# A change to a kernel

A Trainium2 kernel in raw Bass for eight cores. Each change is traced through the code before it is run; then its result is given, and at the end why.

## The inputs

The reference program's inputs, by name, type and shape, before any split over the cores:

~~~text
L0_attn_x: float32 [4, 2048, 2048]
L0_attn_w_qkv: float32 [2048, 6144]
L0_attn_w_g: float32 [2048, 2048]
L0_attn_w_proj: float32 [2048, 2048]
L0_attn_gn_weight: float32 [2048]
L0_attn_gn_bias: float32 [2048]
L0_ffn_simple_bias: float32 [2048]
L0_ffn_w_down: float32 [32, 2048]
L0_ffn_w_up: float32 [2048, 32]
L0_ffn_w_router: float32 [3, 2048]
L0_ffn_ln1_scale: float32 [2048]
L0_ffn_ln1_bias: float32 [2048]
L0_ffn_wq: float32 [2048, 2048]
L0_ffn_wk: float32 [2048, 2048]
L0_ffn_wv: float32 [2048, 2048]
L0_ffn_wo: float32 [2048, 2048]
L0_ffn_ln2_scale: float32 [2048]
L0_ffn_ln2_bias: float32 [2048]
L0_ffn_w_ff1: float32 [8192, 2048]
L0_ffn_w_ff2: float32 [2048, 8192]
~~~

## The kernel

This version passes the check below. Parts that the changes do not touch are left out, as marked.

~~~python
import numpy as np
import ml_dtypes
from contextlib import ExitStack
import concourse.bass as bass
import concourse.mybir as mybir
from concourse import bacc
from concourse.bass_utils import run_bass_kernel_spmd
F32 = mybir.dt.float32
BF16 = mybir.dt.bfloat16
I32 = mybir.dt.int32
U32 = mybir.dt.uint32
AF = mybir.ActivationFunctionType
ALU = mybir.AluOpType
AX = mybir.AxisListType
P = 128
BFDT = ml_dtypes.bfloat16
C = 2048
# ... lines 18 to 24 stand in the diff
U_F1, U_F2, U_WD, U_N = 160, 224, 288, 289
F_VEC, F_IOTA, F_EYE, F_ONE, F_KCOL, F_B, F_EPS, F_EPS1, F_TINY, F_N = \
    0, 96, 608, 736, 864, 880, 881, 882, 883, 884
GNW, GNB, LN1S, LN1B, LN2S, LN2B = range(6)
# ... lines 29 to 32 left out
class Role:
    def __init__(self, left, own, parts):
        self.L, self.OT = left, own
        self.TT = left + own
        self.OWN, self.TK = own * P, self.TT * P
        self.own_ch, self.all_ch = chunks(self.OWN), chunks(self.TK)
        self.ranges = []
        t0 = 0
        for n in parts:
            self.ranges.append((t0, n, t0 * P, n * P))
            t0 += n
        self.NR = len(parts)
        self.range_of = [r for r, (t, n, _, _) in enumerate(self.ranges) for _ in range(n)]
# ... lines 46 to 52 left out
    def plan_s0(self):
        L, TT = self.L, self.TT
        it = []
        def v(p, t):
            it.append(("V", p, t))
            if 1 <= t <= L:
                it.append(("S", p, t - 1))
        nv = 0
        for t in range(TT):
            it.append(("T", t))
# ... lines 63 to 65 left out
            else:
                if 1 <= t <= L:
                    it.append(("K", 0, t - 1))
# ... lines 69 to 74 left out
        for p in range(1, 4):
            for t in range(L):
                it.append(("K", p, t))
# ... lines 78 to 83 left out
    def plan_pieces(self):
# ... lines 85 to 91 left out
        nt = len(own_ch)
# ... lines 93 to 114 left out
        step = 1 if self.L else 2
        for st in range(self.OT):
# ... lines 117 to 127 left out
    def plan_ffn(self):
# ... lines 129 to 161 left out
        for h in range(H):
            big = [x for x in ph[h + 1] if x[0] in ("FK", "FV")]
            T = 4 * len(big)
# ... lines 165 to 171 left out
    def plan_units(self):
        L, TT = self.L, self.TT
        un, self.umap = [], {}
# ... lines 175 to 197 left out
        for ct in range(CT):
# ... lines 199 to 228 left out
        for ct in range(CT):
            add(("WO", ct), U_WO + ct, s[k % 8], ("wo", (ct, self.NR - 1)))
            k += 1
        for q in range(4):
            for i in range(16):
                add(("F1", q * 16 + i), U_F1 + q * 16 + i, s[k % 8], ("f1", (q * 16 + i, self.NR - 1)))
                k += 1
            for ct in range(CT):
                add(("F2", q, ct), U_F2 + q * 16 + ct, s[k % 8], ("f2", (q, ct, self.NR - 1)))
                k += 1
        self.units = un
        def after(m):
            u = max(self.umap[x[:2]] for x in self.pieces[:m + 1] if x[0] in ("K", "Q", "G"))
            return u + 8
        ex = {}
        ex.setdefault(after(self.pidx[("R1",)]), []).append(("wup",))
        for st in range(self.OT):
# ... lines 246 to 248 left out
            ex.setdefault(after(m), []).append(("slot", st))
        self.extra = ex
        f1 = [(f, r) for r in range(self.NR) for f in range(4)]
        f1 += [(f, r) for f in range(4, 16) for r in range(self.NR)]
        self.ff = [("F1", f, r) for f, r in f1]
        for q in range(4):
            if q:
                self.ff += [("F1", f, r) for f in range(q * 16, q * 16 + 16) for r in range(self.NR)]
# ... lines 257 to 262 stand in the diff
        self.full, self.known = False, {}
        self.now = {}
    def up(self, sem, key, n=1):
        self.now[sem] = self.now.get(sem, 0) + n
        self.known[sem, key] = self.now[sem]
        return n
    def at(self, sem, key):
        return self.known[sem, key] if self.full else 1
# ... lines 271 to 277 left out
class Mem:
    def __init__(self, nc, tag):
        self.nc, self.tag, self.top = nc, tag, 16512
        self.peak = 0
    def new(self, name, shape, dtype):
        n = 1
        for s in shape[1:]:
            n *= s
        b = n * (2 if dtype == BF16 else 4)
        b = (b + 31) // 32 * 32
        t = self.nc.alloc_sbuf_tensor_at(self.tag + name, list(shape), dtype, offset=self.top)
        self.top += b
        self.peak = max(self.peak, self.top)
        assert self.top <= 229344, (name, self.top)
        return t
class Bufs:
    def __init__(self, nc, r, tag, ps):
        m = Mem(nc, tag)
        L, OT, TT, OWN, TK = r.L, r.OT, r.TT, r.OWN, r.TK
        self.ps = ps
        self.cf = m.new("cf", [P, F_N], F32)
# ... lines 299 to 309 left out
        self.m2 = m.new("m2", [P, 2, 16], BF16)
# ... lines 311 to 313 left out
        self.sb6 = m.new("sb6", [P, 4, 8], F32)
        self.idf = m.new("idf", [P, OT], F32)
        self.val = m.new("val", [P, OT], F32)
# ... lines 317 to 325 stand in the diff
        rtop = m.top
# ... lines 327 to 333 stand in the diff
        z1 = m.top
        self.v = m.new("v", [P, OT, C], BF16)
        z2 = m.top
        self.yn = m.new("yn", [P, CT, OWN], BF16)
        z3 = m.top
        m.top = z2
        self.xb = [m.new(f"xb{i}", [P, C], F32) for i in range(3)]
        m.top = z3
# ... lines 342 to 350 left out
        self.xt = [m.new(f"xt{i}", [P, C], BF16) for i in range(2)]
        end = m.top
        m.top = xt
        self.w0 = m.new("w0", [P, C], F32)
        m.top = end
        self.wr = m.new("wr", [P, 2, C], F32)
        m.top = z3b
        self.kb = [m.new(f"kb{i}", [P, OWN], BF16) for i in range(2)]
        self.qb = [m.new(f"qb{i}", [P, OWN], BF16) for i in range(2)]
# ... lines 360 to 363 left out
        self.st = [m.new(f"st{i}", [P, P], BF16) for i in range(2)]
# ... lines 365 to 367 left out
        self.tab = [m.new(f"tab{1 - i}", [P, 4, OWN], BF16) for i in range(2)][::-1]
        m.top = z3
        self.posb = m.new("posb", [P, OWN], F32)
        z3d = m.top
        self.lrm = m.new("lrm", [P, OWN], BF16)
        self.wup = m.new("wup", [P, C], BF16)
        self.rsb = m.new("rsb", [P, OWN], F32)
        gap = m.top
        self.mkr = m.new("mkr", [P, OWN], BF16)
        assert m.top <= zs
        m.top = zs
# ... lines 379 to 384 left out
        self.m1 = m.new("m1", [P, P], BF16)
        self.xg = [m.new(f"xg{i}", [P, C], BF16) for i in range(2)]
        m.top = z1
        self.stg = m.new("stg", [P, C], F32)
        m.top = z1
        self.xs = m.new("xs", [P, CT, OWN], BF16)
        m.top = zs
        self.z = [m.new(f"z{i}", [P, 512], BF16) for i in range(2)]
        self.g = [m.new(f"g{i}", [P, 512], BF16) for i in range(2)]
        m.top = gap
        self.sx = m.new("sx", [P, 512], BF16)
        self.so = [m.new(f"so{i}", [P, 512], BF16) for i in range(1)]
        assert m.top <= zs
        m.top = z3e
        self.so += [m.new(f"so{i}", [P, 512], BF16) for i in range(1, 3)]
        self.xp = [m.new(f"xp{i}", [P, 512], F32) for i in range(3)]
        self.xnp = [m.new(f"xnp{i}", [P, 512], BF16) for i in range(3)]
        self.yo = [m.new(f"yo{i}", [P, 512], F32) for i in range(3)]
        m.top = z2
        self.q = m.new("q", [P, H, OWN], BF16)
        m.top = z1
# ... lines 406 to 408 left out
        self.fk = [m.new(f"fk{i}", [P, TK], BF16) for i in range(2)]
        self.c = [m.new(f"c{i}", [P, OWN], F32) for i in range(2)]
        assert m.top <= z2
# ... lines 412 to 416 left out
        if L:
            assert m.top <= z2
# ... lines 419 to 422 left out
        m.top = x0
        self.x2 = m.new("x2", [P, CT, OWN], F32)
        assert m.top <= z2
        m.top = z2
        self.x2n = m.new("x2n", [P, CT, OWN], BF16)
        m.top = z3
        self.h = m.new("h", [P, 16, OWN], BF16)
        m.top = z3 + 4 * OWN * 2
        self.xr = [m.new(f"xr{i}", [P, OWN], BF16) for i in range(3)]
        self.xc = [m.new(f"xc{i}", [P, W], BF16) for i in range(3)]
        self.xq = [m.new(f"xq{i}", [P, W], BF16) for i in range(3)]
        self.ms = m.new("ms", [P, OWN], F32)
        self.rv = m.new("rv", [P, OWN], F32)
# ... lines 436 to 445 stand in the diff
        self.r, self.b, self.d, self.s, self.c = r, b, d, s, c
    def slot(self, key):
        return self.r.units[self.r.umap[key]][1]
    def wsem(self, key):
        return "w%d" % self.slot(key)
    def fvec(self, k, ct):
        return self.b.cf[:, F_VEC + k * CT + ct:F_VEC + k * CT + ct + 1]
    def fcol(self, k):
        return self.b.cf[:, k:k + 1]
    def bf(self, bank):
        return self.b.ps[bank][:].bitcast(BF16)
    def freed(self, m):
        kind = self.r.pieces[m][0]
        if kind in ("K", "Q"):
            return "pfd", m
        if kind in ("G", "MK", "RR", "PB", "PR"):
# ... lines 462 to 465 left out
    def pe_s0(self, pe):
        r, b, s, c = self.r, self.b, self.s, self.c
        eye = b.cb[:, B_EYE:B_EYE + P]
        pe.wait_ge(s["cst"], c.at("cst", 1))
        pe.wait_ge(s["pz"], c.at("pz", 7))
        for x in r.s0:
            kind, t = x[0], x[-1]
            if kind == "T":
# ... lines 474 to 476 left out
                for k in range(8):
                    i = pe.transpose(self.bf(6)[:, k * P:(k + 1) * P],
                                     b.xt[t % 2][:, k * P:(k + 1) * P], eye)
# ... lines 480 to 482 left out
                for k in range(8):
                    i = pe.transpose(self.bf(7)[:, k * P:(k + 1) * P],
                                     b.xt[t % 2][:, (k + 8) * P:(k + 9) * P], eye)
# ... lines 486 to 556 left out
    def dve_group(self, dve, n):
        r, b, s, c = self.r, self.b, self.s, self.c
        kind, p, t = r.groups[n]
        ps = b.ps[n % 4]
        dve.wait_ge(s["g"], c.at("g", n))
        if kind == "K":
# ... lines 563 to 570 left out
            dve.tensor_tensor(b.tl[0][:], ps[:], cos, op=ALU.mult).then_inc(s["dve"], c.up("dve", ("dk", (n, 0))))
            dve.tensor_tensor(b.tl[1][:].rearrange(half, two=2, e=64),
                              ps[:].rearrange(half, two=2, e=64)[:, :, ::-1, :],
                              sin.rearrange(half, two=2, e=64),
                              op=ALU.mult).then_inc(s["dve"], c.up("dve", ("dk", (n, 1))))
# ... lines 576 to 581 left out
        dve.tensor_reduce(red, ps3, axis=AX.X, op=ALU.add).then_inc(s["dve"], c.up("dve", ("dk", (n, 0))))
# ... lines 583 to 591 left out
        dve.scalar_tensor_tensor(dst.rearrange("p (h e) -> p h e", e=P),
                                 red.unsqueeze(2).broadcast_to([P, 4, P]), -1.0 / P, ps3,
                                 op0=ALU.mult, op1=ALU.add).then_inc(s["ge"], c.up("ge", n))
# ... lines 595 to 603 left out
    def dve_s0(self, dve):
# ... lines 605 to 609 left out
        nt = seq.index(("T", r.TT - 1)) + 1
# ... lines 611 to 620 left out
        for x in seq[:nt]:
            if x[0] == "T":
                t = x[1]
                dve.wait_ge(s["rs"], c.at("rs", t))
                dve.tensor_scalar(b.nm[:, t:t + 1], b.mv[:, t, 0:1], b.rs[:, t:t + 1], -1.0,
                                  op0=ALU.mult, op1=ALU.mult).then_inc(s["nm"], c.up("nm", t))
# ... lines 627 to 629 left out
                dve.tensor_copy(b.xn[:, 8:16, t * P:(t + 1) * P],
                                self.bf(7).rearrange("p (a n) -> p a n", n=P)
                                ).then_inc(s["td"], c.up("td", t))
            elif x[0] != "S":
# ... lines 634 to 636 left out
        dve.tensor_tensor(b.lv[:], b.rs[:], b.rs[:], op=ALU.mult).then_inc(s["rp0"], c.up("rp0", 2))
        first, k = n, 0
        while n < len(r.groups):
# ... lines 640 to 649 left out
        while k < 2 * r.OT:
# ... lines 651 to 653 left out
        m0, m1, m2 = b.mk[:, 0, :], b.mk[:, 1, :], b.mk[:, 2, :]
        ta, tb, tc = b.mt[:, 0, :], b.mt[:, 1, :], b.mt[:, 2, :]
        dve.wait_ge(s["rt"], c.at("rt", 2 * r.OT - 1))
        dve.tensor_scalar(ta, d1, 0.0, None, op0=ALU.is_ge).then_inc(s["dve"], c.up("dve", ("dm", 0)))
        dve.tensor_scalar(tb, d2, 0.0, None, op0=ALU.is_ge).then_inc(s["dve"], c.up("dve", ("dm", 1)))
        dve.tensor_tensor(tc, d2, d1, op=ALU.is_ge).then_inc(s["dve"], c.up("dve", ("dm", 2)))
        dve.wait_ge(s["dve"], c.at("dve", ("dm", 2)))
        dve.tensor_tensor(m0, ta, tb, op=ALU.mult).then_inc(s["dve"], c.up("dve", ("dm", 3)))
        dve.wait_ge(s["dve"], c.at("dve", ("dm", 3)))
        dve.tensor_tensor(ta, m0, tc, op=ALU.mult).then_inc(s["dve"], c.up("dve", ("dm", 4)))
# ... lines 664 to 672 stand in the diff
        for (t0, nt, _, _) in r.ranges:
            dve.memset(b.mt[:, 0, t0:t0 + 1], 0.0).then_inc(s["dve"], c.up("dve", ("dm", k)))
            k += 1
            for o in range(t0 + 1, t0 + nt):
                dve.wait_ge(s["dve"], c.at("dve", ("dm", k - 1)))
                dve.tensor_tensor(b.mt[:, 0, o:o + 1], b.mt[:, 0, o - 1:o], m2[:, o - 1:o],
                                  op=ALU.add).then_inc(s["dve"], c.up("dve", ("dm", k)))
                k += 1
        dve.wait_ge(s["dve"], c.at("dve", ("dm", k - 1)))
        for i, (t0, nt, _, _) in enumerate(r.ranges):
            e = t0 + nt - 1
            dve.tensor_tensor(b.ml[:, i:i + 1], b.mt[:, 0, e:e + 1], m2[:, e:e + 1],
                              op=ALU.add).then_inc(s["dve"], c.up("dve", ("dm", k)))
            k += 1
        dve.tensor_copy(b.m2[:, 1, 0:r.OT], b.mt[:, 0, :]).then_inc(s["dve"], c.up("dve", ("dm", "end")))
# ... lines 688 to 700 left out
    def sp_s0(self, sp):
        r, b, d, s, c = self.r, self.b, self.d, self.s, self.c
        xa = d["x_all"].rearrange("(t p) c -> t p c", p=P)
        rows = d["xn_rows"].rearrange("(t p) c -> t p c", p=P)
        for t in range(3):
            if t == 1:
                sp.dma_start(out=b.cf[:], in_=d["cf"]).then_inc(s["cst"], c.up("cst", 0, 16))
# ... lines 708 to 721 left out
        if r.L:
            while nk < 3:
# ... lines 724 to 743 left out
        sp.dma_start(out=b.w0[:], in_=d["wr"][0:1, :].partition_broadcast(P)
                     ).then_inc(s["wr"], c.up("wr", 2, 16))
# ... lines 746 to 757 left out
    def pe_s1(self, pe):
        r, b, s, c = self.r, self.b, self.s, self.c
        eye = b.cb[:, B_EYE:B_EYE + P]
# ... lines 761 to 766 left out
        for m, x in enumerate(r.pieces):
# ... lines 768 to 781 left out
            elif kind == "R1":
                pe.wait_ge(s["dve"], c.at("dve", ("dm", "end")))
# ... lines 784 to 788 left out
            elif kind == "R2":
                t0, nt, _, _ = r.ranges[x[1]]
                pe.wait_ge(s["dve"], c.at("dve", ("d6", 3)))
                for j in range(nt):
                    pe.wait_ge(s["oh"], c.at("oh", t0 + j))
# ... lines 794 to 798 left out
            elif kind in ("PB", "PR", "RR"):
                if kind == "RR":
                    t0, nt = r.all_ch[x[1]][0] // P, r.all_ch[x[1]][1] // P
                else:
                    t0, nt, _, _ = r.ranges[x[1]]
# ... lines 804 to 836 left out
    def pe_scores(self, pe, a, eye):
        r, b, s, c = self.r, self.b, self.s, self.c
        h, cc = divmod(a, r.NCH)
        ps, col = b.ps[3 + a % 2], cc * 256
        kb, qb = b.kb[h % 2], b.qb[h % 2]
        pe.wait_ge(s["rot"], c.at("rot", r.pidx[("Q", h, col // 512)]))
# ... lines 843 to 854 left out
    def pe_values(self, pe, a):
        r, b, s, c = self.r, self.b, self.s, self.c
        h, cc = divmod(a, r.NCH)
        y, col = b.ps[5 + a % 2], cc * 256
# ... lines 859 to 946 left out
    def dve_s1(self, dve):
# ... lines 948 to 950 left out
        for m, x in enumerate(r.pieces):
# ... lines 952 to 955 left out
            if m in r.at_sc:
# ... lines 957 to 962 left out
                dve.tensor_tensor(b.sc[a % 2][:], b.ps[3 + a % 2][:, 0:384], mask,
                                  op=ALU.mult).then_inc(s["mk"], c.up("mk", a))
# ... lines 965 to 973 left out
            if m in r.at_e2:
# ... lines 975 to 977 left out
                dve.tensor_tensor(b.yn[:, h, cc * 256:cc * 256 + 256], b.ps[5 + a % 2][:, 0:256],
                                  b.ln[a % 2][:], op=ALU.mult).then_inc(s["yn"], c.up("yn", a))
# ... lines 980 to 992 left out
            elif kind == "R1":
                dve.wait_ge(s["pc"], c.at("pc", m))
                dve.wait_ge(s["dve"], c.at("dve", ("dm", "end")))
                dve.tensor_scalar(b.nreg[:, 0:r.NR], ps[:, 32:32 + r.NR], 1.0, None,
                                  op0=ALU.max).then_inc(s["dve"], c.up("dve", ("nr", 0)))
                dve.scalar_tensor_tensor(b.slc[:], ps[:, 0:r.OT], 1.0e4, b.mk[:, 2, :], op0=ALU.add,
                                         op1=ALU.mult).then_inc(s["pfx"], c.up("pfx", m))
# ... lines 1000 to 1027 left out
    def dve_ahead(self, dve, m):
        r, b, s, c = self.r, self.b, self.s, self.c
        kind, i = r.pieces[m][0], r.pieces[m][-1]
        if kind in ("PB", "PR", "RR"):
            if kind == "RR":
                t0, nt, col = r.all_ch[i][0] // P, r.all_ch[i][1] // P, b.rp
                dve.wait_ge(s["act"], c.at("act", ("rp", 1)))
            else:
                t0, nt = r.ranges[i][0:2]
                col = b.idf if kind == "PB" else b.rsl
# ... lines 1038 to 1041 left out
            for k in range(nt):
                dve.tensor_scalar(b.dg[k][:], b.cf[:, F_EYE:F_EYE + P], col[:, t0 + k:t0 + k + 1],
                                  None, op0=ALU.mult).then_inc(s["dg"], c.up("dg", (m, k)))
        elif kind == "R2":
            t0, nt, _, w = r.ranges[i]
# ... lines 1047 to 1049 left out
            for j in range(nt):
                dve.tensor_scalar(b.oh[j][:, 0:w], b.cf[:, F_IOTA:F_IOTA + w],
                                  b.slc[:, t0 + j:t0 + j + 1], None,
                                  op0=ALU.is_equal).then_inc(s["oh"], c.up("oh", t0 + j))
        elif kind == "MK":
# ... lines 1055 to 1057 left out
            for k in range(cw // P):
# ... lines 1059 to 1061 left out
                dve.tensor_scalar(b.m1[:], b.cb[:, B_A1:B_A1 + P], b.mk[:, 1, o:o + 1], None,
                                  op0=ALU.mult).then_inc(s["dve"], c.up("dve", ("dw", (m, k))))
                dve.wait_ge(s["dve"], c.at("dve", ("dw", (m, k))))
                dve.scalar_tensor_tensor(b.mw[k][:], b.cb[:, B_A0:B_A0 + P], b.mk[:, 0, o:o + 1],
                                         b.m1[:], op0=ALU.mult, op1=ALU.add
                                         ).then_inc(s["mw"], c.up("mw", (m, k)))
    def dve_rotate(self, dve, m, x):
        r, b, s, c = self.r, self.b, self.s, self.c
        kind, h, ch = x
        ps = b.ps[m % 3]
        c0, cw = r.own_ch[ch]
# ... lines 1073 to 1080 left out
        dve.tensor_tensor(t1[:, 0:cw], ps[:, 0:cw], tab[:, k, c0:c0 + cw],
                          op=ALU.mult).then_inc(s["dve"], c.up("dve", ("dr", (m, 0))))
        dve.tensor_tensor(t2[0:64, 0:cw], ps[64:128, 0:cw], tab[64:128, k + 1, c0:c0 + cw],
                          op=ALU.mult).then_inc(s["dve"], c.up("dve", ("dr", (m, 1))))
        dve.tensor_tensor(t2[64:128, 0:cw], ps[0:64, 0:cw], tab[0:64, k + 1, c0:c0 + cw],
                          op=ALU.mult).then_inc(s["pfd"], c.up("pfd", m))
# ... lines 1087 to 1089 left out
    def dve_slots(self, dve, m, k):
        r, b, s, c = self.r, self.b, self.s, self.c
        t0, nt, _, w = r.ranges[k]
        ps = b.ps[m % 3]
# ... lines 1094 to 1096 left out
        dve.tensor_copy(b.sb6[:, 0:nt, 0:6], ps[:, 0:nt * 8].rearrange("p (a n) -> p a n", n=8)[:, :, 0:6]
                        ).then_inc(s["pfx"], c.up("pfx", m))
        dve.wait_ge(s["pfx"], c.at("pfx", m))
        def col(i):
            return b.sb6[:, 0:nt, i:i + 1]
        def to(t):
# ... lines 1103 to 1126 stand in the diff
        lc = len(r.own_ch) - 1
        for h in range(H):
            t = "tab%d" % (h % 2)
            if h < 2:
# ... lines 1131 to 1135 left out
            sp.dma_start(out=b.tab[h % 2][:], in_=d["tabf"][h][:, 0:4 * r.OWN].rearrange(
                "p (k n) -> p k n", k=4)).then_inc(s[t], c.up(t, h, 16))
        sp.wait_ge(s["dve"], c.at("dve", ("slc", 0)))
        for k, row in enumerate((32, 64)):
            sp.dma_start(out=b.stg[row:row + 1, :], in_=d["sbias"]).then_inc(s["sbr"], c.up("sbr", k, 16))
        self.sp_slots(sp)
    def sp_slots(self, sp):
# ... lines 1143 to 1146 left out
        for k in range(4):
            sp.dma_start(out=d["xs"][:, k * 4 * r.OWN:(k + 1) * 4 * r.OWN].rearrange(
                "p (a n) -> p a n", n=r.OWN), in_=b.xs[:, k * 4:k * 4 + 4, :]
# ... lines 1150 to 1177 left out
    def act_s3(self, act):
        r, b, s, c = self.r, self.b, self.s, self.c
        N = 4 * r.OT
        todo = self.norm_steps()
        k = 0
        for n in range(N):
# ... lines 1184 to 1187 left out
            while k < len(todo) * (n + 1) // N:
# ... lines 1189 to 1191 left out
            if n >= 3:
                act.wait_ge(s["so%d" % (n % 3)], c.at("so%d" % (n % 3), n - 3))
                act.wait_ge(s["sgd"], c.at("sgd", n - 3))
            act.activation(b.so[n % 3][:], b.ps[n % 3][:], AF.Copy).then_inc(s["scp"], c.up("scp", n))
    def dve_s3(self, dve):
        r, b, s, c = self.r, self.b, self.s, self.c
        N = 4 * r.OT
        todo = self.norm_steps()
        k = 0
        for n in range(N):
            x = n % 3
            dve.wait_ge(s["u"], c.at("u", n))
# ... lines 1204 to 1211 stand in the diff
            dve.wait_ge(s["scp"], c.at("scp", n))
            dve.wait_ge(s["gl"], c.at("gl", n))
            if n:
                dve.wait_ge(s["yd"], c.at("yd", n - 1))
            dve.tensor_tensor(b.sx[:], b.so[x][:], b.g[n % 2][:], op=ALU.mult
# ... lines 1217 to 1220 left out
            dve.tensor_tensor(b.yo[x][:], b.xp[x][:], b.sx[:], op=ALU.add
                              ).then_inc(s["yd"], c.up("yd", n))
    def norm_steps(self):
        r = self.r
        st = []
        for c0, cw in r.all_ch:
            st += [("t", ct, c0, cw) for ct in range(CT)]
        return [("s", ct, 0, r.OWN) for ct in range(CT)] + st
    def dve_norm(self, dve, k, x):
        r, b, s, c = self.r, self.b, self.s, self.c
        kind, ct, c0, cw = x
# ... lines 1232 to 1238 left out
        dve.scalar_tensor_tensor(t, t, self.fvec(LN1S, ct), sc, op0=ALU.mult, op1=ALU.mult
# ... lines 1240 to 1242 left out
        kind, ct, c0, cw = x
# ... lines 1244 to 1246 left out
    def sp_s3(self, sp):
        r, b, d, s, c = self.r, self.b, self.d, self.s, self.c
        N = 4 * r.OT
        def load(n):
            p, t = divmod(n, r.OT)
# ... lines 1252 to 1255 left out
            sp.dma_start(out=b.xnp[x][:], in_=d["xn_rows"][t * P:(t + 1) * P, p * 512:(p + 1) * 512]
                         ).then_inc(s["xl%d" % x], c.up("xl%d" % x, ("n", n), 16))
            sp.dma_start(out=b.xp[x][:], in_=d["x_all"][(r.L + t) * P:(r.L + t + 1) * P,
                                                       p * 512:(p + 1) * 512]
                         ).then_inc(s["xl%d" % x], c.up("xl%d" % x, n, 16))
        for n in range(min(3, N)):
            load(n)
        for n in range(N):
            p, t = divmod(n, r.OT)
            x = n % 3
            sp.wait_ge(s["scp"], c.at("scp", n))
            sp.dma_start(out=d["s_rows"][t * P:(t + 1) * P, p * 512:(p + 1) * 512], in_=b.so[x][:]
                         ).then_inc(s["so%d" % x], c.up("so%d" % x, n, 16))
# ... lines 1269 to 1275 left out
    def pe_regs(self, pe):
# ... lines 1277 to 1279 left out
        for k in range(r.NR):
            val = pe.value_load(b.nreg[0:1, k:k + 1], min_val=1, max_val=r.ranges[k][3])
# ... lines 1282 to 1301 left out
    def act_q(self, act):
        r, b, s, c = self.r, self.b, self.s, self.c
        for n in range(H * r.NR):
# ... lines 1305 to 1307 left out
            act.activation(b.q[:, h, c0:c0 + cw], b.ps[5 + n % 3][:, 0:cw], AF.Copy,
                           scale=float(P) ** -0.5).then_inc(s["qe"], c.up("qe", n))
# ... lines 1310 to 1363 left out
    def rows_landed(self, e):
        s, c = self.s, self.c
        N = 4 * self.r.OT
        for x in range(3):
            n = max(q for q in range(N) if q % 3 == x)
            e.wait_ge(s["so%d" % x], c.at("so%d" % x, n))
            e.wait_ge(s["out%d" % x], c.at("out%d" % x, n))
# ... lines 1371 to 1379 left out
    def pe_tile(self, pe, ti, ones):
# ... lines 1381 to 1399 left out
        _, _, c0, cw = r.ranges[k]
# ... lines 1401 to 1410 left out
        end = j == r.key_tiles[k] - 1
# ... lines 1412 to 1414 left out
        pe.matmul(self.width(b.ps[6 + g % 2][:, 0:cw], k), ones, p, start=(j == 0),
                  stop=end).then_inc(s["fa"], c.up("fa", ti))
# ... lines 1417 to 1432 left out
    def act_s4(self, act):
# ... lines 1434 to 1437 left out
        for what, x in self.ffn_steps():
# ... lines 1439 to 1443 left out
            if what == "begin":
                if x[0] == "QN":
# ... lines 1446 to 1449 left out
                    if e >= 2:
                        act.wait_ge(s["fp"], c.at("fp", r.fidx[("QN",) + divmod(e - 2, r.NR)]))
# ... lines 1452 to 1456 left out
            if x[0] == "FK":
# ... lines 1458 to 1461 left out
                if e >= 2:
                    act.wait_ge(s["fp"], c.at("fp", r.fidx[("KN",) + divmod(e - 2, nk)]))
# ... lines 1464 to 1498 left out
        cw = r.ranges[k][3]
# ... lines 1500 to 1543 left out
    def dve_tile(self, dve, ti):
# ... lines 1545 to 1557 left out
        if 0 <= tm < H * r.TL and self.masked(tm % r.TL):
# ... lines 1559 to 1563 left out
            dve.scalar_tensor_tensor(p, b.posb[:, c0:c0 + cw],
                                     b.cf[:, F_KCOL + o:F_KCOL + o + 1], p, op0=ALU.is_ge,
                                     op1=ALU.mult).then_inc(s["msk"], c.up("msk", tm))
# ... lines 1567 to 1573 left out
        _, _, c0, cw = r.ranges[k]
        g = h * r.NR + k
        dve.wait_ge(s["rd"], c.at("rd", g))
        dve.tensor_tensor(b.q[:, h, c0:c0 + cw], b.ps[4 + g % 2][:, 0:cw], b.rd[g % 2][:, 0:cw],
                          op=ALU.mult).then_inc(s["cx"], c.up("cx", g))
    def pe_s5(self, pe):
        r, b, s, c = self.r, self.b, self.s, self.c
        mean = b.cb[:, B_MEANC:B_MEANC + P]
        NR = r.NR
        pe.wait_ge(s["cx"], c.at("cx", H * NR - 1))
        steps = [(ct, k) for ct in range(CT) for k in range(NR)]
        for n, (ct, k) in enumerate(steps):
# ... lines 1586 to 1601 left out
        ct, k = divmod(n, r.NR)
        cw = r.ranges[k][3]
# ... lines 1604 to 1610 left out
    def act_s5(self, act):
        r, b, s, c = self.r, self.b, self.s, self.c
        NR = r.NR
        for n in range(CT * NR):
            ct, k = divmod(n, NR)
            _, _, c0, cw = r.ranges[k]
            x2 = b.x2[:, ct, c0:c0 + cw]
# ... lines 1618 to 1620 left out
            act.activation(b.xc[n % 3][:, 0:cw], x2, AF.Copy).then_inc(s["xc"], c.up("xc", n))
            act.activation(b.xq[n % 3][:, 0:cw], x2, AF.Square).then_inc(s["xq"], c.up("xq", n))
        for k in range(NR):
# ... lines 1624 to 1629 left out
            for ct in range(CT):
                n = k * CT + ct
                act.wait_ge(s["tb"], c.at("tb", n))
# ... lines 1633 to 1635 left out
    def dve_s5(self, dve):
        r, b, s, c = self.r, self.b, self.s, self.c
        NR = r.NR
# ... lines 1639 to 1649 left out
        for k in range(NR):
# ... lines 1651 to 1655 left out
            dve.tensor_tensor(rv, ms, ms, op=ALU.mult).then_inc(s["dve"], c.up("dve", ("vm", (k, 1))))
            dve.wait_ge(s["dve"], c.at("dve", ("vm", (k, 1))))
            dve.tensor_tensor(rv, b.ps[5 + k][:, 0:cw], rv, op=ALU.subtract).then_inc(s["vr"], c.up("vr", k))
        for k in range(NR):
# ... lines 1660 to 1662 left out
            for ct in range(CT):
                n = k * CT + ct
                ta, tb = b.ta[n % 2][:, 0:cw], b.tb[n % 2][:, 0:cw]
                dve.tensor_tensor(ta, b.x2[:, ct, c0:c0 + cw], ms, op=ALU.subtract
# ... lines 1667 to 1670 left out
                dve.tensor_tensor(tb, ta, rv, op=ALU.mult).then_inc(s["tb"], c.up("tb", n))
    def sp_s5(self, sp):
        r, b, d, s, c = self.r, self.b, self.d, self.s, self.c
        for ct in range(CT):
# ... lines 1675 to 1679 left out
            sp.dma_start(out=b.xr[ct % 3][:], in_=d["xs"][:, ct * r.OWN:(ct + 1) * r.OWN]
                         ).then_inc(s[x], c.up(x, ct, 16))
    def pe_s6(self, pe):
        r, b, s, c = self.r, self.b, self.s, self.c
        eye = b.cb[:, B_EYE:B_EYE + P]
        pe.wait_ge(s["vr"], c.at("vr", r.NR - 1))
        for n, x in enumerate(r.ff):
# ... lines 1687 to 1704 left out
                    rhs = b.h[:, kt, c0:c0 + cw]
                i = pe.matmul(self.width(ps[:, 0:cw], k), wt[:, kt * P:(kt + 1) * P],
                              self.width(rhs, k), start=(kt == 0), stop=(kt == CT - 1))
            if x[0] == "F1":
# ... lines 1709 to 1728 stand in the diff
    def act_s6(self, act):
        r, b, s, c = self.r, self.b, self.s, self.c
        for n, x in enumerate(r.ff):
            k = x[-1]
            _, _, c0, cw = r.ranges[k]
            if x[0] == "F1":
                act.wait_ge(s["f1"], c.at("f1", (x[1], k)))
# ... lines 1736 to 1746 stand in the diff
        for n, x in enumerate(r.ff):
            if x[0] == "F1":
                continue
            k = x[-1]
            _, _, c0, cw = r.ranges[k]
            x2 = b.x2[:, x[2], c0:c0 + cw]
            dve.wait_ge(s["f2"], c.at("f2", x[1:]))
# ... lines 1754 to 1783 stand in the diff
            w = "w%d" % slot
# ... lines 1785 to 1797 stand in the diff
            pool.wait_ge(s["dve"], c.at("dve", ("slc", 0)))
            pool.memset(b.wup[:], 0.0).then_inc(s["wz"], c.up("wz", 0))
            pool.wait_ge(s["wz"], c.at("wz", 0))
            pool.dma_start(out=b.wup[0:32, :], in_=d["wupT"]).then_inc(s["wup"], c.up("wup", 0, 16))
            return
        st = x[1]
# ... lines 1804 to 1809 left out
        if st >= 2:
            pool.wait_ge(s["pc"], c.at("pc", r.pidx[("TS", st - 2, 1)]))
        pool.indirect_dma_start(
# ... lines 1813 to 1846 stand in the diff
        self.pe_s3(pe)
        self.pe_q(pe)
        self.pe_s4(pe)
# ... lines 1850 to 1866 left out
    def sp(self, sp):
        r, s, c = self.r, self.s, self.c
        self.sp_s0(sp)
        self.sp_s1(sp)
        self.sp_s3(sp)
        self.sp_s5(sp)
# ... lines 1873 to 1880 stand in the diff
    nc = bacc.Bacc("TRN2", target_bir_lowering=False)
    with ExitStack() as es:
        def inp(n, shape, dt=F32):
            return nc.dram_tensor(n, shape, dt, kind="ExternalInput").ap()
        def tmp(n, shape, dt=BF16):
            return nc.dram_tensor(n, shape, dt, kind="Internal").ap()
        d = {
            "x_all": inp("x_all", [2048, C]), "wu": inp("wu", [U_N, P, C]),
            "cf": inp("cf", [P, F_N]), "cb": inp("cb", [P, B_N], BF16),
            "tabf": inp("tabf", [H, P, 4 * 1280], BF16),
            "tabk": inp("tabk", [4, 10, P, 2, 512], BF16),
            "wr": inp("wr", [3, C]), "wupT": inp("wupT", [32, C]), "sbias": inp("sbias", [1, C]),
# ... lines 1893 to 1899 stand in the diff
        bodies = [Body(r, Bufs(nc, r, t, ps), d, s, cn)
                  for r, t, cn in zip(ROLES, ("a_", "b_"), counts)]
        block = es.enter_context(nc.Block())
# ... lines 1903 to 1946 left out
def unit_cols(w):
    n = w.shape[1] // P
    return w.reshape(CT, P, n, P).transpose(2, 1, 0, 3).reshape(n, P, C)
def unit_rows(w):
    return w.reshape(4, 4, P, 4, 512).transpose(3, 0, 2, 1, 4).reshape(16, P, C)
# ... lines 1952 to 1976 left out
def tables(role):
# ... lines 1978 to 1990 left out
    co, si = cs(own)
# ... lines 1992 to 1998 left out
    if role.L:
        left = np.arange(role.L * P, dtype=np.float64)
        co, si = cs(left)
# ... lines 2002 to 2005 left out
def const_f(inp):
    cf = np.zeros((P, F_N), np.float32)
# ... lines 2008 to 2015 left out
    cf[[32, 64], F_B] = 1.0
# ... lines 2017 to 2023 left out
    up = (np.arange(P)[:, None] <= np.arange(P)[None, :])
# ... lines 2025 to 2048 left out
    for core in range(8):
# ... lines 2050 to 2060 left out
    for core in range(8):
# ... lines 2062 to 2064 left out
~~~

## The check

Each version is built for the chip and then run in the instruction-level simulator with its race detector on. The run must end, and the outputs must be finite and agree with the reference within bounds. A version can fail by a data race, a semaphore race, a deadlock, NaN or inf, wrong values, a read of memory that it has not written, or a refusal by the build. The simulator fills memory that was never written with NaN and refuses most reads of bytes that still belong to an earlier tile.

## Change 1, to the kernel above

~~~diff
--- before.py
+++ after.py
@@ -18,7 +18,7 @@
 CT = 16
 H = 16
 EPS = 1e-5
-SKIP = 1.0e6
+BACK = [(0, 8), (8, 12), (12, 16)]
 LOG_EXP = "natural_log_exp_and_others"
 U_RV, U_RKT, U_PJ, U_FV = 0, 16, 32, 48
 U_RK, U_RQ, U_G, U_FQ, U_FK, U_WO = 64, 80, 96, 112, 128, 144
@@ -257,6 +257,11 @@
             for ct in range(CT):
                 self.ff += [("F2", q, ct, r) for r in range(self.NR)]
         self.ffidx = {x: n for n, x in enumerate(self.ff)}
+        step = (self.OT + 3) // 4
+        self.back_at = {}
+        for st in range(self.OT):
+            self.back_at.setdefault(8 + st // step, []).append((0, st))
+            self.back_at.setdefault(12 + st // step, []).append((1, st))
 ROLES = [Role(0, 10, [4, 3, 3]), Role(10, 6, [3, 3])]
 class Count:
     def __init__(self):
@@ -317,9 +322,8 @@
         self.rsl = m.new("rsl", [P, OT], F32)
         self.id4 = m.new("id4", [P, OT], F32)
         self.gx = m.new("gx", [P, OT], U32)
-        self.xi = m.new("xi", [P, 4, OT], U32)
-        self.si = m.new("si", [P, 4, OT], U32)
-        self.oi = m.new("oi", [P, 4, OT], U32)
+        self.oi = m.new("oi", [P, 3, OT], U32)
+        self.kp = m.new("kp", [P, OT], F32)
         self.kmx = m.new("kmx", [P, 2, 4], F32)
         self.kma = m.new("kma", [P, 2], F32)
         self.ring = [m.new(f"ring{i}", [P, C], BF16) for i in range(8)]
@@ -327,7 +331,8 @@
         self.R = m.new("R", [P, TK], F32)
         end = m.top
         m.top = rtop
-        self.yt = [m.new(f"yt{i}", [P, 512], F32) for i in range(2)]
+        self.sgb = [m.new(f"sgb{i}", [P, OWN], BF16) for i in range(2)]
+        assert m.top <= end
         m.top = end
         x0 = m.top
         self.xn = m.new("xn", [P, CT, TK], BF16)
@@ -436,10 +441,13 @@
         self.ta = [m.new(f"ta{i}", [P, W], F32) for i in range(2)]
         self.tb = [m.new(f"tb{i}", [P, W], BF16) for i in range(2)]
         m.top = z2
-        self.sgb = m.new("sgb", [P, 4, OWN], BF16)
-        self.xo = [m.new(f"xo{i}", [P, 512], F32) for i in range(OT)]
-        self.sv = [m.new(f"sv{i}", [P, 512], BF16) for i in range(OT)]
+        self.sv = [m.new(f"sv{i}", [P, C], BF16) for i in range(OT)]
         assert m.top <= z3
+        m.top = x0
+        self.sgb += [m.new(f"sgb{i}", [P, OWN], BF16) for i in range(2, 8)]
+        self.y = []
+        while m.top + 4096 <= x0 + 8 * OWN * 4 and len(self.y) < 6:
+            self.y.append(m.new(f"y{len(self.y)}", [P, 1024], F32))
         self.peak = m.peak
 class Body:
     def __init__(self, r, b, d, s, c):
@@ -664,9 +672,9 @@
         dve.wait_ge(s["dve"], c.at("dve", ("dm", 4)))
         dve.tensor_tensor(m1, tc, ta, op=ALU.subtract).then_inc(s["dve"], c.up("dve", ("dm", 5)))
         dve.wait_ge(s["dve"], c.at("dve", ("dm", 5)))
-        dve.tensor_tensor(tb, m0, m1, op=ALU.add).then_inc(s["dve"], c.up("dve", ("dm", 6)))
+        dve.tensor_tensor(b.kp[:], m0, m1, op=ALU.add).then_inc(s["dve"], c.up("dve", ("dm", 6)))
         dve.wait_ge(s["dve"], c.at("dve", ("dm", 6)))
-        dve.tensor_scalar(m2, tb, -1.0, 1.0, op0=ALU.mult, op1=ALU.add).then_inc(s["dve"], c.up("dve", ("dm", 7)))
+        dve.tensor_scalar(m2, b.kp[:], -1.0, 1.0, op0=ALU.mult, op1=ALU.add).then_inc(s["dve"], c.up("dve", ("dm", 7)))
         dve.wait_ge(s["dve"], c.at("dve", ("dm", 7)))
         dve.tensor_copy(b.m2[:, 0, 0:r.OT], m2).then_inc(s["dve"], c.up("dve", ("dm", 8)))
         k = 9
@@ -1103,24 +1111,24 @@
             return t[:, t0:t0 + nt].unsqueeze(2)
         dve.tensor_tensor(to(b.idf), col(0), col(1), op=ALU.add).then_inc(s["dve"], c.up("dve", ("dx", (k, 0))))
         dve.tensor_tensor(to(b.rsl), col(3), col(4), op=ALU.add).then_inc(s["dve"], c.up("dve", ("dx", (k, 1))))
-        dve.tensor_scalar(to(b.val), col(2), -SKIP, SKIP, op0=ALU.mult,
+        dve.tensor_scalar(to(b.val), col(2), -1.0, 1.0, op0=ALU.mult,
                           op1=ALU.add).then_inc(s["dve"], c.up("dve", ("dx", (k, 2))))
         dve.wait_ge(s["dve"], c.at("dve", ("dx", (k, 1))))
         dve.tensor_tensor(to(b.rsl), to(b.rsl), col(5), op=ALU.add).then_inc(s["dve"], c.up("dve", ("dx", (k, 3))))
         dve.tensor_copy(b.gx[:, t0:t0 + nt], b.idf[:, t0:t0 + nt]).then_inc(s["dve"], c.up("dve", ("dx", (k, 4))))
-        for g in range(4):
-            i4 = b.id4[:, t0:t0 + nt]
-            if g:
-                dve.wait_ge(s["dve"], c.at("dve", ("dx", (k, "i", g - 1))))
-            dve.tensor_scalar(i4, b.idf[:, t0:t0 + nt], 4.0, float(g), op0=ALU.mult,
-                              op1=ALU.add).then_inc(s["dve"], c.up("dve", ("dx", (k, "q", g))))
-            dve.wait_ge(s["dve"], c.at("dve", ("dx", (k, "q", g))))
-            dve.tensor_copy(b.si[:, g, t0:t0 + nt], i4).then_inc(s["dve"], c.up("dve", ("dx", (k, "s", g))))
-            dve.tensor_scalar(b.xi[:, g, t0:t0 + nt], i4, float(r.L * P * 4), None,
-                              op0=ALU.add).then_inc(s["dve"], c.up("dve", ("dx", (k, "x", g))))
-            dve.tensor_tensor(b.oi[:, g, t0:t0 + nt], i4, b.val[:, t0:t0 + nt],
-                              op=ALU.add).then_inc(s["dve"], c.up("dve", ("dx", (k, "i", g))))
-        dve.wait_ge(s["dve"], c.at("dve", ("dx", (k, "i", 3))))
+        v = b.val[:, t0:t0 + nt]
+        dve.wait_ge(s["dve"], c.at("dve", ("dx", (k, 2))))
+        dve.scalar_tensor_tensor(v, b.cf[:, F_KCOL + t0:F_KCOL + t0 + nt], float(r.OWN), v, op0=ALU.add,
+                                 op1=ALU.mult).then_inc(s["dve"], c.up("dve", ("dx", (k, 5))))
+        dve.wait_ge(s["dve"], c.at("dve", ("dx", (k, 5))))
+        i4 = b.id4[:, t0:t0 + nt]
+        dve.tensor_tensor(i4, b.idf[:, t0:t0 + nt], v, op=ALU.add).then_inc(s["dve"], c.up("dve", ("dx", (k, 6))))
+        dve.wait_ge(s["dve"], c.at("dve", ("dx", (k, 6))))
+        for g, (ct0, ct1) in enumerate(BACK):
+            per = CT // (ct1 - ct0)
+            dve.tensor_scalar(b.oi[:, g, t0:t0 + nt], i4, float(per), float(ct0 // (ct1 - ct0)), op0=ALU.mult,
+                              op1=ALU.add).then_inc(s["dve"], c.up("dve", ("dx", (k, "i", g))))
+        dve.wait_ge(s["dve"], c.at("dve", ("dx", (k, "i", len(BACK) - 1))))
         dve.engine_nop().then_inc(s["dve"], c.up("dve", ("ix", k)))
     def sp_s1(self, sp):
         r, b, d, s, c = self.r, self.b, self.d, self.s, self.c
@@ -1204,8 +1212,9 @@
             dve.wait_ge(s["xl%d" % x], c.at("xl%d" % x, n))
             if n >= 2:
                 dve.wait_ge(s["gl"], c.at("gl", n - 2))
-            dve.tensor_tensor(b.z[n % 2][:], b.ps[3 + n % 2][:], b.xnp[x][:],
-                              op=ALU.add).then_inc(s["z"], c.up("z", n))
+            st = n % r.OT
+            dve.scalar_tensor_tensor(b.z[n % 2][:], b.xnp[x][:], b.kp[:, st:st + 1], b.ps[3 + n % 2][:],
+                                     op0=ALU.mult, op1=ALU.add).then_inc(s["z"], c.up("z", n))
             while k < len(todo) * (n + 1) // N:
                 self.dve_norm(dve, k, todo[k])
                 k += 1
@@ -1709,20 +1718,22 @@
                 i.then_inc(s["f1"], c.up("f1", (x[1], k)))
             else:
                 i.then_inc(s["f2"], c.up("f2", (x[1], x[2], k)))
-            if x[0] == "F2" and x[1] == 3 and k == r.NR - 1 and x[2] % 4 == 0 and x[2]:
-                self.pe_back(pe, x[2] // 4 - 1, eye)
-        self.pe_back(pe, 3, eye)
-    def pe_back(self, pe, g, eye):
-        r, b, s, c = self.r, self.b, self.s, self.c
+            if x[0] == "F2" and x[1] == 3 and k == r.NR - 1:
+                for g, st in r.back_at.get(x[2], []):
+                    self.pe_back(pe, g, st, eye)
         for st in range(r.OT):
-            n = g * r.OT + st
-            pe.wait_ge(s["sl7"], c.at("sl7", (g * 4 + 3, r.range_of[st])))
-            if n >= 2:
-                pe.wait_ge(s["yb"], c.at("yb", n - 2))
-            for q in range(4):
-                i = pe.transpose(self.bf(6 + n % 2)[:, q * P:(q + 1) * P],
-                                 b.sgb[:, q, st * P:(st + 1) * P], eye)
-            i.then_inc(s["tb7"], c.up("tb7", n))
+            self.pe_back(pe, 2, st, eye)
+    def pe_back(self, pe, g, st, eye):
+        r, b, s, c = self.r, self.b, self.s, self.c
+        n = g * r.OT + st
+        ct0, ct1 = BACK[g]
+        pe.wait_ge(s["sl7"], c.at("sl7", (ct1 - 1, r.range_of[st])))
+        if n >= 2:
+            pe.wait_ge(s["y7"], c.at("y7", n - 2))
+        for ct in range(ct0, ct1):
+            i = pe.transpose(self.bf(6 + n % 2)[:, (ct - ct0) * P:(ct - ct0 + 1) * P],
+                             b.sgb[ct % 8][:, st * P:(st + 1) * P], eye)
+        i.then_inc(s["tb7"], c.up("tb7", n))
     def gfreed(self, n):
         x = self.r.ff[n]
         return ("ge1", n) if x[0] == "F1" else ("f2e", n)
@@ -1736,11 +1747,12 @@
                 act.activation(b.h[:, x[1] % 16, c0:c0 + cw], b.ps[n % 6][:, 0:cw],
                                AF.Gelu_apprx_tanh).then_inc(s["ge1"], c.up("ge1", n))
             elif x[1] == 3:
-                g, q = divmod(x[2], 4)
                 act.wait_ge(s["f2e"], c.at("f2e", n))
-                if g:
-                    act.wait_ge(s["tb7"], c.at("tb7", (g - 1) * r.OT + r.ranges[k][0] + r.ranges[k][1] - 1))
-                act.activation(b.sgb[:, q, c0:c0 + cw], b.x2[:, x[2], c0:c0 + cw],
+                if x[2] >= 8:
+                    act.wait_ge(s["tb7"], c.at("tb7", r.ranges[k][0] + r.ranges[k][1] - 1))
+                elif x[2] >= 2:
+                    act.wait_ge(s["sl7"], c.at("sl7", (x[2] // 2 - 1, r.NR - 1)))
+                act.activation(b.sgb[x[2] % 8][:, c0:c0 + cw], b.x2[:, x[2], c0:c0 + cw],
                                AF.Silu).then_inc(s["sl7"], c.up("sl7", (x[2], k)))
     def dve_s6(self, dve):
         r, b, s, c = self.r, self.b, self.s, self.c
@@ -1754,30 +1766,33 @@
             if x[1]:
                 dve.wait_ge(s["f2e"], c.at("f2e", r.ffidx[("F2", x[1] - 1, x[2], k)]))
             dve.tensor_tensor(x2, b.ps[n % 6][:, 0:cw], x2, op=ALU.add).then_inc(s["f2e"], c.up("f2e", n))
-            if x[1] == 3 and k == r.NR - 1 and x[2] % 4 == 0 and x[2]:
-                self.dve_back(dve, x[2] // 4 - 1)
-        self.dve_back(dve, 3)
-    def dve_back(self, dve, g):
-        r, b, s, c = self.r, self.b, self.s, self.c
+            if x[1] == 3 and k == r.NR - 1:
+                for g, st in r.back_at.get(x[2], []):
+                    self.dve_back(dve, g, st)
         for st in range(r.OT):
-            n = g * r.OT + st
-            dve.wait_ge(s["tb7"], c.at("tb7", n))
-            dve.wait_ge(s["io%d" % st], c.at("io%d" % st, ("in", g)))
-            y = b.yt[n % 2]
-            if n >= 2:
-                dve.wait_ge(s["y7"], c.at("y7", n - 2))
-            dve.tensor_tensor(y[:], self.bf(6 + n % 2)[:, 0:512], b.sv[st][:],
-                              op=ALU.mult).then_inc(s["yb"], c.up("yb", n))
-            dve.wait_ge(s["yb"], c.at("yb", n))
-            dve.tensor_tensor(b.xo[st][:], b.xo[st][:], y[:], op=ALU.add).then_inc(s["y7"], c.up("y7", n))
+            self.dve_back(dve, 2, st)
+    def dve_back(self, dve, g, st):
+        r, b, s, c = self.r, self.b, self.s, self.c
+        n = g * r.OT + st
+        ct0, ct1 = BACK[g]
+        w = (ct1 - ct0) * P
+        nb = len(b.y)
+        if n == 0:
+            dve.wait_ge(s["sl7"], c.at("sl7", (7, r.NR - 1)))
+        dve.wait_ge(s["tb7"], c.at("tb7", n))
+        dve.wait_ge(s["sv"], c.at("sv", r.OT - 1))
+        if n >= nb:
+            dve.wait_ge(s["yo%d" % (n % nb)], c.at("yo%d" % (n % nb), n - nb))
+        dve.tensor_tensor(b.y[n % nb][:, 0:w], self.bf(6 + n % 2)[:, 0:w], b.sv[st][:, ct0 * P:ct1 * P],
+                          op=ALU.mult).then_inc(s["y7"], c.up("y7", n))
     def pool_units(self, pool):
         r, b, d, s, c = self.r, self.b, self.d, self.s, self.c
         last = {}
         for u, (src, slot, rel) in enumerate(r.units):
             for x in r.extra.get(u, []):
                 self.pool_extra(pool, x)
-            if u == r.umap[("F2", 3, 10)]:
-                self.pool_fetch(pool, 0)
+            if u == r.umap[("F2", 3, 8)]:
+                self.pool_rows(pool)
             if slot in last:
                 f = last[slot]
                 pool.wait_ge(s[f[0]], c.at(*f))
@@ -1785,13 +1800,15 @@
             key = [k for k, v in r.umap.items() if v == u][0]
             pool.dma_start(out=b.ring[slot][:], in_=d["wu"][src]).then_inc(s[w], c.up(w, key, 16))
             last[slot] = rel
-        self.rows = pool.to_reg(r.OWN * 4 - 1)
-        for g in range(4):
-            self.pool_store(pool, g)
-            if g < 3:
-                self.pool_fetch(pool, g + 1)
-        for st in range(r.OT):
-            pool.wait_ge(s["io%d" % st], c.at("io%d" % st, ("out", 3)))
+        for g in range(len(BACK)):
+            for st in range(r.OT):
+                self.pool_store(pool, g, st)
+        self.stored(pool)
+    def stored(self, e):
+        r, b, s, c = self.r, self.b, self.s, self.c
+        N, nb = len(BACK) * r.OT, len(b.y)
+        for x in range(nb):
+            e.wait_ge(s["yo%d" % x], c.at("yo%d" % x, max(n for n in range(N) if n % nb == x)))
     def pool_extra(self, pool, x):
         r, b, d, s, c = self.r, self.b, self.d, self.s, self.c
         if x[0] == "wup":
@@ -1813,34 +1830,27 @@
             out=b.xg[st % 2][:], out_offset=None, in_=d["xn_rows"][0:r.OWN, :],
             in_offset=bass.IndirectOffsetOnAxis(ap=b.gx[:, st:st + 1], axis=0)
         ).then_inc(s[g], c.up(g, st, 16))
-    def pool_fetch(self, pool, g):
+    def pool_rows(self, pool):
         r, b, d, s, c = self.r, self.b, self.d, self.s, self.c
-        if g == 0:
-            pool.wait_ge(s["f1"], c.at("f1", (63, r.NR - 1)))
-            for x in range(3):
-                n = max(q for q in range(4 * r.OT) if q % 3 == x)
-                pool.wait_ge(s["so%d" % x], c.at("so%d" % x, n))
-                pool.wait_ge(s["out%d" % x], c.at("out%d" % x, n))
+        pool.wait_ge(s["f1"], c.at("f1", (63, r.NR - 1)))
+        self.rows_landed(pool)
         for st in range(r.OT):
-            if g:
-                pool.wait_ge(s["io%d" % st], c.at("io%d" % st, ("out", g - 1)))
             pool.indirect_dma_start(
-                out=b.xo[st][:], out_offset=None, in_=d["x_all"][0:r.TK, :].rearrange("t (k n) -> (t k) n", n=512),
-                in_offset=bass.IndirectOffsetOnAxis(ap=b.xi[:, g, st:st + 1], axis=0)
-            ).then_inc(s["io%d" % st], c.up("io%d" % st, ("x", g), 16))
-            pool.indirect_dma_start(
-                out=b.sv[st][:], out_offset=None, in_=d["s_rows"][0:r.OWN, :].rearrange("t (k n) -> (t k) n", n=512),
-                in_offset=bass.IndirectOffsetOnAxis(ap=b.si[:, g, st:st + 1], axis=0)
-            ).then_inc(s["io%d" % st], c.up("io%d" % st, ("in", g), 16))
-    def pool_store(self, pool, g):
+                out=b.sv[st][:], out_offset=None, in_=d["s_rows"][0:r.OWN, :],
+                in_offset=bass.IndirectOffsetOnAxis(ap=b.gx[:, st:st + 1], axis=0)
+            ).then_inc(s["sv"], c.up("sv", st, 16))
+    def pool_store(self, pool, g, st):
         r, b, d, s, c = self.r, self.b, self.d, self.s, self.c
-        for st in range(r.OT):
-            pool.wait_ge(s["y7"], c.at("y7", g * r.OT + st))
-            pool.indirect_dma_start(
-                out=d["out"][0:r.OWN, :].rearrange("t (k n) -> (t k) n", n=512),
-                out_offset=bass.IndirectOffsetOnAxis(ap=b.oi[:, g, st:st + 1], axis=0),
-                in_=b.xo[st][:], in_offset=None, bounds_check=self.rows, oob_is_err=False
-            ).then_inc(s["io%d" % st], c.up("io%d" % st, ("out", g), 16))
+        n = g * r.OT + st
+        ct0, ct1 = BACK[g]
+        w = (ct1 - ct0) * P
+        y = "yo%d" % (n % len(b.y))
+        pool.wait_ge(s["y7"], c.at("y7", n))
+        pool.indirect_dma_start(
+            out=d["out"].rearrange("t (k n) -> (t k) n", n=w),
+            out_offset=bass.IndirectOffsetOnAxis(ap=b.oi[:, g, st:st + 1], axis=0),
+            in_=b.y[n % len(b.y)][:, 0:w], in_offset=None, compute_op=ALU.add
+        ).then_inc(s[y], c.up(y, n, 16))
     def pe(self, pe):
         self.pe_s0(pe)
         self.pe_s1(pe)
@@ -1873,8 +1883,7 @@
         for x in range(3):
             n = max(q for q in range(4 * r.OT) if q % 3 == x)
             sp.wait_ge(s["out%d" % x], c.at("out%d" % x, n))
-        for st in range(r.OT):
-            sp.wait_ge(s["io%d" % st], c.at("io%d" % st, ("out", 3)))
+        self.stored(sp)
     def pool(self, pool):
         self.pool_units(pool)
 def program(counts):
@@ -1893,7 +1902,7 @@
             "role": inp("role", [1, 1], I32),
             "xn_rows": tmp("xn_rows", [1280, C]), "s_rows": tmp("s_rows", [1280, C]),
             "xs": tmp("xs_rows", [P, CT * 1280]),
-            "out": nc.dram_tensor("out_own", [1280, C], F32, kind="ExternalOutput").ap(),
+            "out": nc.dram_tensor("out_own", [2560, C], F32, kind="ExternalOutput").ap(),
         }
         ps = [es.enter_context(nc.psum_tensor(f"ps{k}", [P, 512], F32)) for k in range(8)]
         s = Sems(nc, es)
~~~

### Trace

1. Hunks in order.
 - `SKIP` goes and `BACK` comes: channel groups 0–8, 8–12, 12–16.
 - `back_at` schedules the back-transposes.
 - `xi`, `si` go, `oi` becomes [P,3,OT], and `kp` is new.
 - `sgb[0..1]` take the place of `yt` over `R`; `sgb[2..7]` and `y` lie over `x2`; `sv` becomes full rows at `z2`.
 - The mask sum goes to `kp`. Slot indices are recomputed with `KCOL`. `z` becomes xnp*kp+ps.
 - `pe_back`, the Silu waits, `dve_back`, `pool_rows` and `pool_store` are rewritten. The store accumulates, with semaphores `yo*` and `sv`; `io*` and `yb` go.
 - `out_own` grows to 2560 rows.

2. Space. `sv` takes OT*4096 bytes. `yn` from `z2` to `z3` takes 16*OWN*2 = 4096*OT, exactly equal, so the assert holds. `sgb[0..1]` take 4*OWN bytes against `R` of 4*TK: 5120 of 5120 for role 0, 3072 of 8192 for role 1. The `y` loop starts at x0+12*OWN and ends by x0+32*OWN: 25600 bytes give 6 buffers for role 0, 15360 give 3 for role 1. The persistent part shrinks.

3. Does `sgb` overwrite live `x2`? `x2[ct]` has 4*OWN bytes, so `sgb[2]`, `sgb[3]` cover `x2[0]`, `sgb[4..5]` cover `x2[1]`, and `sgb[6..7]` cover `x2[2]`. Silu for ct=2 and 3 waits on sl7 (0, NR-1), for 4 and 5 on (1, NR-1), for 6 and 7 on (2, NR-1). Each Silu input was final, by `f2e` at q=3. `y` covers `x2[3..7]`, and its first write follows `sl7` (7, NR-1). No live `x2` byte is lost.

4. Is a reused `sgb` slot still being read? For ct>=8 the wait is tb7 at the last slot of the range: 3, 6, 9 for role 0. Group 0 reads `sgb[0..7]` of exactly those columns. Group 1 reads `sgb[0..3]`, group 2 `sgb[4..7]`, and nothing writes them after ct 11 and ct 15. The reuse is ordered.

5. Can the schedule lock up? Role 0: step=(10+3)//4=3; group 0 runs slots 0–2 at ct 8, 3–5 at 9, 6–8 at 10, 9 at 11. ACT at ct 8, range 0, stalls until slot 3, at ct 9. PE reaches ct 9 on banks freed by `f2e`, which DVE gives without ACT. Group 1 begins at ct 12 and needs `sl7` (11, range), after slot 9 at ct 11. Role 1 with 3 `y` buffers: n=3 waits on the store of n=0, which Pool issues only after all units. Unit F2(3,15) waits for the slot released by F2(3,7), already past by ct 8. `pool_rows` waits on f1 (63), whose weights are already issued. No cycle appears.

6. PSUM: n uses bank 6+n%2; eight bf16 transposes of 128 columns fill 1024*2 = 2048 bytes, one bank. PE waits on `y7` n-2, the reader of that bank. The last step of `pe_s6` before used the same banks. DVE reads one PSUM input and the SBUF row `sv`, which is legal. The `z` operation also has a single PSUM input, with `kp[:, st]`, st = n%OT, the t of `sp_s3`.

7. Semaphores. `sv` is shared by OT gathers in flight, but the wait is for the OT-1 total, which only full completion of all meets. Each `yo` semaphore has one DMA in flight, since y[n%nb] is refilled only after n-nb landed. `y7` rises in DVE order. `sv` bytes were `x2n`, last read by F1 row 63, and `pool_rows` waits for it.

8. Does an accumulate meet the base rows? `self.rows_landed(pool)` waits for `so*` and `out*` at their last n, before the gathers and therefore before the stores. The skill's DMA page says that an accumulate reads its destination and writes later, and that indices in one DMA must be unique. Valid slots have distinct `idf`. Stores of different g touch different columns: g=0 index 2*i, w=1024; g=1 4*i+2; g=2 4*i+3, w=512. So valid rows do not clash.

9. Arithmetic: a selected row has kp=0 so z=ps. Correct output needs ps to be zero there and the gate function to map 0 to 0. The mask products that would make it so, and the activation behind `gl`, lie in left-out lines. `mw` is built from mk 0 and 1 only, consistent with masking. This stays open, without evidence of error.

10. Where do empty slots go? Before, `val` moved them past `bounds_check=self.rows, oob_is_err=False`, so nothing was stored. Now val = 1-col(2), which is 1 on an empty slot, then v=(KCOL+OWN)*1. An empty slot has idf=0 from the empty one-hot, so i4 = OWN+KCOL. With KCOL as the key position, used against `posb`, role 0 gives slot 5 of tile 3: 1280+389 = 1669; the last is 1280+1279 = 2559, inside 2560. The indices stay unique and in bounds.

11. Who wrote row 1669 before the add? The store is `compute_op=ALU.add` without a bounds check, so it reads the destination. The only other writers of `out` are the `sp_s3` rows awaited by `out*`; their code is unchanged and wrote within a tensor of 1280 rows. Every row from 1280 up in role 0 is therefore unwritten when the accumulate reads it. `out_own` is only declared as an `ExternalOutput`; no printed line clears it, and no memset or DMA for the spare rows is in the diff. Unselected tokens leave empty slots in any normal routing, so this happens already at group 0, in the first store whose tile holds an empty slot.

12. What does that read yield? The simulator fills unwritten memory with NaN, so the spare row would become NaN+value. Whether the gathering lines slice off rows from OWN up is left out. In the old version role 1's rows 768–1279 were also unwritten, so spare NaN at rest was tolerated; but there nothing read them. The new element is the read itself, by the accumulating DMA, of bytes that this kernel has never written.

13. Remaining places: `kp` is written at dm 6 before `m2`, long before stage 3. `oi` is U32 from an fp32 tensor_scalar with exact integers up to 10239. The in-place `v` waits for dx (k,2), `i4` for dx 5. These close.

14. Weighing: buffers, banks, semaphores and schedule hold. The one fault the printed lines show is the accumulate into never-written spare rows, met on every schedule that has an empty slot. It could be harmless if the output tensor starts cleared or if DMA adds are not checked. The forecast is a failure by reading unwritten memory, with NaN as its other possible label.

Verdict before the run: it reads memory that it has not written, or goes out of bounds (chance of passing: 42 in 100).

### Result

The version passed the check. It also gave the right result on a Trainium2 chip.

## Why change 1 passed

A near version failed with a data race:

~~~text
RaceCondition: Single-core race (core 0)
WRITE(a_y5_221) without proper synchronization with prior op READ(a_x2_182) which is Activation instruction #1702, but this WRITE is only synchronized with Activation instructions through #1701.
Prior Instruction I-41085 : ACT Activation wait:S[s_sl7]>=9 out=[dt.bfloat16@a_sgb7_215_set+896:[[1280, 128], [1, 384]]] in=[dt.float32@a_x2_182_set+9856:[[20480, 128], [1, 384]], 0, 1, 0] func=ActivationFunctionType.Silu  update:S[s_sl7]++1
[cut]
~~~

From that version to this one:

~~~diff
--- before.py
+++ after.py
@@ -1778,4 +1778,6 @@
         w = (ct1 - ct0) * P
         nb = len(b.y)
+        if n == 0:
+            dve.wait_ge(s["sl7"], c.at("sl7", (7, r.NR - 1)))
         dve.wait_ge(s["tb7"], c.at("tb7", n))
         dve.wait_ge(s["sv"], c.at("sv", r.OT - 1))
~~~

The riskiest place is the overlay of `b.y` on live `x2`. In role 0, `OWN` is 1280, so `x2[7]` takes bytes 35840 to 40960 from `x0`. Six `sgb` buffers of 2560 bytes put `y[0]` at 15360 and `y[5]` at 35840 to 39936. The Silu of ct 7, range 2 reads `x2` elements 9856 to 10239, bytes 39424 to 40960, so 512 bytes are shared.

The near version lacked `dve.wait_ge(s["sl7"], c.at("sl7", (7, r.NR - 1)))` under `if n == 0`. Its `y[5]` write at n=5, the first use, waited on `tb7` and `sv`, and of these only `tb7` follows any Silu; the next `y[5]` write, n=11, is in group 1 and follows Silus of ct 11. For slot 5, PE waits on `("sl7", (ct1 - 1, r.range_of[st]))`, which is range 1. This fits the message: the write was ordered through Activation #1701 but not #1702, whose input `a_x2_182_set+9856` is range 2.

The added wait asks for `sl7` 24 (eight ct by three ranges) before any `y` write. ACT's last reads of `x2[3]` to `x2[7]` are then done, and later DVE work follows in program order. It cannot lock: the ct 7 Silus need only `f2e` and the `sl7` count of ct 2, both already due.

The rule that unordered overlapping accesses race comes from the check; the pair comes from the message.

The trace in hindsight. Steps 11 and 12 went wrong, and step 14 rested on them. Step 11 traced the add into rows from `OWN` up correctly, but "no printed line clears it" was turned into a failing read. It was assumed that bytes of an `ExternalOutput` nobody wrote would stop the run or be judged. The run shows that such bytes did not make this version fail. Whether the buffer is preset or those rows are dropped is not printed.

Step 12 held the counter-evidence and discounted it. In the passing kernel, role 1 stored only to `d["out"][0:r.OWN, :]`, 768 of 1280 rows, and still passed a check on finite outputs. So, by the printed lines, output rows left unwritten were already tolerated at rest; that an add into such rows does no harm is shown by this run alone. Step 10's unique indices, in rows from `OWN` up, also keep any spare content away from the real rows.

Step 3 did reach the real risk and its arithmetic holds, but it named the wait without quoting the line and did not show why `tb7` alone falls short. Step 9 stayed open; the result shows no wrong value there.

To carry over. When new buffers are laid over a tensor that is consumed range by range, compare the bytes of each buffer with the last reader's range, and check that the wait covers that range and not only the range of the slot being written. Do not count spare output rows at rest as a fault when the passing kernel already leaves output rows unwritten; an add that reads such rows is a separate question, which turns on whether the output buffer is preset or those rows are dropped.
